# A change to a kernel

A Trainium2 kernel in Tile. Each change is traced through the code before it is run; then its result is given, and at the end why.

## The inputs

From the reference program:

~~~python
kernel_name = 'mk_xattn_ffn_d1_seqx_r4_fa3e8d'
~~~

The reference program's inputs, by name, type and shape:

~~~text
x: float32 [8, 256, 512]
fside_S2_0: float32 [256]
ctx_2048: float32 [8, 256, 512]
L0_xattn_k: float32 [32, 512]
L0_ffn_gate_w: float32 [8, 512]
L0_ffn_shared_wg: float32 [704, 512]
L0_ffn_shared_wu: float32 [704, 512]
L0_ffn_shared_wd: float32 [512, 704]
L0_ffn_exp_wg: float32 [8, 352, 512]
L0_ffn_exp_wu: float32 [8, 352, 512]
L0_ffn_exp_wd: float32 [8, 512, 352]
~~~

## The kernel

This version passes the check below.

~~~python
from contextlib import ExitStack
import concourse.bass as bass
import concourse.tile as tile
from concourse import mybir
from concourse.masks import make_identity
from concourse._compat import with_exitstack
F32 = mybir.dt.float32
I32 = mybir.dt.int32
AF = mybir.ActivationFunctionType
ALU = mybir.AluOpType
AX = mybir.AxisListType
PE = mybir.EngineType.PE
P = 128
B, D, L = 8, 256, 512
NH = 8
H = D // NH
NT = 16
R = D // NT
NTOK = NT * P
NLB = L // P
NCHUNK = 4
TPC = NT // NCHUNK
TC = TPC * P
NEXP = 8
FF = 352
F_TILES = [(0, 128), (128, 128), (256, 96)]
SFF = 2 * FF
NSF = 6
LAST = SFF % P
NGU = 2 * NLB * FF
NWD = len(F_TILES) * L
NBLK = 2 * NTOK // P + NEXP - 1
CPE = NTOK // P
NSURE = NBLK - 3
Q = 32
NQ = P // Q
EPS = 1e-5
WARM = 6
SCALE = 2.5
@with_exitstack
def tile_xattn_moe(
    ctx: ExitStack,
    tc: tile.TileContext,
    x: bass.AP,
    cT: bass.AP,
    toep: bass.AP,
    skip: bass.AP,
    gwT: bass.AP,
    sgu: bass.AP,
    sd: bass.AP,
    egu: bass.AP,
    ed: bass.AP,
    out: bass.AP,
):
    nc = tc.nc
    V, G, A, T, S = nc.vector, nc.gpsimd, nc.scalar, nc.tensor, nc.sync
    ctx.enter_context(tc.manual_schedule())
    PS = bass.MemoryType.PSUM
    def pool(name, bufs=1, stack=ctx, **kw):
        return stack.enter_context(tc.tile_pool(name=name, bufs=bufs, **kw))
    shared_scope, conv_scope, ps_scope = ExitStack(), ExitStack(), ExitStack()
    const = pool("const")
    small = pool("small", 2)
    dram = pool("dram", space=bass.MemoryType.DRAM)
    rows = pool("rows", 4)
    shp = pool("shp", stack=shared_scope)
    cvp = pool("cvp", 3, stack=conv_scope, side="right")
    ps_cv = pool("ps_cv", 3, stack=ps_scope, space=PS)
    ps_gu = pool("ps_gu", 3, stack=ps_scope, space=PS)
    ps_tp = pool("ps_tp", 2, stack=ps_scope, space=PS)
    x1, x2, ctxT, tzs = {}, {}, {}, {}
    def load_tile(t):
        if t < NT:
            x1[t] = cvp.tile([P, L], F32, tag="x1", name=f"x1_{t}")
            S.dma_start(out=x1[t], in_=x[t])
            ctxT[t] = cvp.tile([P, NLB, B, R], F32, tag="ctx", name=f"ctxT_{t}", bufs=6)
            S.dma_start(out=ctxT[t], in_=cT[t])
    def load_residual(t):
        if t < NT:
            x2[t] = shp.tile([P, L], F32, tag="x2", name=f"x2_{t}", bufs=10)
            S.dma_start(out=x2[t], in_=x[t])
    def load_toeplitz(h):
        if h < H:
            tzs[h] = cvp.tile([P, L], F32, tag="tz", name=f"tz_{h}", bufs=4)
            S.dma_start(out=tzs[h], in_=toep[h])
    load_tile(0)
    load_toeplitz(0)
    load_tile(1)
    load_toeplitz(1)
    ones = const.tile([P, P], F32, name="ones")
    G.memset(ones, 1.0)
    filler = rows.tile([P, 2 * P], F32, tag="xg", name="filler")
    G.memset(filler, 0.0)
    ident = const.tile([P, P], F32, name="ident")
    make_identity(nc, ident)
    skip_sb = const.tile([P, D], F32, name="skip_sb")
    S.dma_start(out=skip_sb, in_=skip.partition_broadcast(P))
    gw_sb = const.tile([P, NLB, 32], F32, name="gw_sb")
    G.memset(gw_sb, 0.0)
    S.dma_start(out=gw_sb[:, :, :NEXP], in_=gwT.rearrange("(k p) e -> p k e", p=P))
    load_tile(2)
    load_toeplitz(2)
    rank = const.tile([P, NEXP], F32, name="rank")
    base = const.tile([P, NEXP], F32, name="base")
    for e in range(NEXP):
        G.memset(rank[:, e : e + 1], float(NEXP - e))
        G.memset(base[:, e : e + 1], float(NTOK * e))
    upper = const.tile([P, P], F32, name="upper")
    G.memset(upper, 1.0)
    G.affine_select(
        out=upper,
        in_=upper,
        pattern=[[1, P]],
        compare_op=ALU.is_gt,
        fill=0.0,
        base=0,
        channel_multiplier=-1,
    )
    def iota(name, n, step, mult, base=0, dtype=F32):
        t = const.tile([P, n], dtype, name=name)
        G.iota(
            t,
            pattern=[[step, n]],
            base=base,
            channel_multiplier=mult,
            allow_small_or_imprecise_dtypes=True,
        )
        return t
    tokoff = iota("tokoff", NT, P, 1, base=-NTOK)
    lane = iota("lane", 1, 0, 1)
    blockno = iota("blockno", NBLK, 1, 0)
    thresh = iota("thresh", CPE, P, 0)
    quarter = const.tile([P, 1], F32, name="quarter")
    for q in range(NQ):
        G.memset(quarter[q * Q : (q + 1) * Q], float(q))
    place = const.tile([P, NEXP], F32, name="place")
    G.tensor_copy(place, base)
    xn_d = dram.tile([NTOK + P, L], F32, name="xn_d")
    xv_d = [dram.tile([P, L], F32, name=f"xv_d{t}") for t in range(NT)]
    NCOL = NEXP * CPE
    table = dram.tile([P * NCOL, 2], F32, name="table")
    zero = rows.tile([P, L], F32, tag="xg", name="zero")
    G.memset(zero, 0.0)
    S.dma_start(out=table.rearrange("(p c) f -> p (c f)", p=P), in_=zero[:, : 2 * NCOL])
    S.dma_start(out=xn_d[NTOK:, :], in_=zero)
    S.dma_start(out=out[NTOK:, :], in_=zero)
    wsh = shp.tile([P, NLB, 2 * SFF], F32, name="wsh")
    wshd = shp.tile([P, NSF, L], F32, name="wshd")
    def load_shared():
        S.dma_start(out=wsh, in_=sgu)
        S.dma_start(
            out=wshd[:, : NSF - 1], in_=sd[: (NSF - 1) * P].rearrange("(t p) d -> p t d", p=P)
        )
        for half in range(2):
            S.dma_start(
                out=wshd[half * LAST : (half + 1) * LAST, NSF - 1], in_=sd[(NSF - 1) * P :]
            )
    def stats(mv, n, src):
        st = small.tile([P, V.BN_STATS_DIM], F32, tag="st", name=f"st{n}")
        V.bn_stats(st, src)
        V.bn_aggr(mv, st)
    def rstd_of(mvs, n, m):
        r = small.tile([P, m], F32, tag="rstd", name=f"rstd{n}")
        V.tensor_scalar_add(r, mvs[:, :m, 1], EPS)
        A.activation(r, r, AF.Sqrt)
        V.reciprocal(r, r)
        nb = small.tile([P, 2], F32, tag="nb", name=f"nb{n}")
        V.scalar_tensor_tensor(nb[:, :m], mvs[:, :m, 0], -1.0, r, ALU.mult, ALU.mult)
        return [(r[:, i : i + 1], nb[:, i : i + 1]) for i in range(m)]
    def normed(xn, src, rb):
        A.activation(xn, src, AF.Identity, scale=rb[0], bias=rb[1])
    def transposed(dst, src, n):
        pt = ps_tp.tile([P, NLB, P], F32, tag="tp", name=f"pt{n}")
        for k in range(NLB):
            T.transpose(pt[:, k, :], src[:, k * P : (k + 1) * P], ident)
        A.copy(dst, pt)
    vT, convT, xfT, xn1, xn2 = {}, {}, {}, {}, {}
    def make_vT(t):
        vT[t] = cvp.tile([P, NLB, B, R], F32, tag="vT", name=f"vT_{t}")
        transposed(vT[t].rearrange("p k b r -> p k (b r)"), xn1.pop(t), f"v_{t}")
    xq = {}
    def quarters(key, rows_d):
        xq[key] = cvp.tile([P, NQ, P], F32, tag="xq", name=f"xq_{key[0]}{key[1]}", bufs=3)
        for q in range(NQ):
            S.dma_start(
                out=xq[key][q * Q : (q + 1) * Q],
                in_=rows_d[:, q * P : (q + 1) * P].rearrange("(c b) m -> b c m", b=Q),
            )
    def squares_T(dst, key):
        V.transpose(
            dst.rearrange("p k (c b) -> p c k b", b=Q),
            xq.pop(key).rearrange("p c (k a) -> p c k a", a=Q),
        )
    def first_norm(t, rb):
        xn = cvp.tile([P, NQ, NLB, Q], F32, tag="xn1", name=f"xn1_{t}", bufs=2)
        normed(xn, x1.pop(t).rearrange("p (k s a) -> p s k a", s=NQ, a=Q), rb)
        A.dma_start(out=xv_d[t], in_=xn.rearrange("p s k a -> p (s k a)"))
    def square_vT(t):
        vT[t] = cvp.tile([P, NLB, B, R], F32, tag="vT", name=f"vT_{t}")
        squares_T(vT[t].rearrange("p k b r -> p k (b r)"), ("v", t))
    def second_norm(t, rb):
        xn = cvp.tile([P, L], F32, tag="xn2", name=f"xn2_{t}", bufs=2)
        normed(xn, x2[t], rb)
        A.dma_start(out=xn_d[t * P : (t + 1) * P, :], in_=xn)
        if t < NT - 1:
            return
        xn2[t] = cvp.tile([P, NLB, NQ, Q], F32, tag="xn1", name="xn2_kqa", bufs=2)
        A.copy(xn2[t], xn.rearrange("p (q k a) -> p k q a", q=NQ, a=Q))
    def xfT_of(t):
        c, i = divmod(t, TPC)
        if i == 0:
            xfT[c] = shp.tile([P, NLB, TPC, P], F32, tag="xfT", name=f"xfT_{c}", bufs=2)
        return xfT[c][:, :, i, :]
    def square_xfT(t):
        squares_T(xfT_of(t), ("f", t))
    def make_xfT(t):
        transposed(xfT_of(t), xn2.pop(t).rearrange("p k q a -> p (k q a)"), f"f_{t}")
    kvs = {}
    def head_cols(h):
        t, hh = divmod(h, 2)
        return t, slice(hh * NH, (hh + 1) * NH)
    def make_kv(h):
        if h >= H:
            return
        t, cols = head_cols(h)
        kv = cvp.tile([P, NLB, B, NH, NH], F32, tag="kv", name=f"kv_{h}")
        for mb in range(NLB):
            G.tensor_tensor(
                kv[:, mb],
                vT[t][:, mb, :, cols].unsqueeze(2).to_broadcast([P, B, NH, NH]),
                ctxT[t][:, mb, :, cols].unsqueeze(3).to_broadcast([P, B, NH, NH]),
                ALU.mult,
            )
        kvs[h] = kv
    def conv_products(h):
        kv, tz = kvs.pop(h), tzs.pop(h)
        pss = []
        for lb in range(NLB):
            ps = ps_cv.tile([P, B, NH, NH], F32, tag="cv", name=f"cv_{h}_{lb}")
            for mb in range(lb + 1):
                T.matmul(
                    ps.rearrange("p b j i -> p (b j i)"),
                    lhsT=tz[:, (lb - mb) * P : (lb - mb + 1) * P],
                    rhs=kv[:, mb].rearrange("p b j i -> p (b j i)"),
                    start=(mb == 0),
                    stop=(mb == lb),
                )
            yield ps
    def weigh(h, lb, ps):
        t, cols = head_cols(h)
        if h % 2 == 0 and lb == 0:
            convT[t] = cvp.tile([P, NLB, B, R], F32, tag="conv", name=f"convT_{t}")
        prod = cvp.tile([P, B, NH, NH], F32, tag="prod", name=f"prod_{h}_{lb}", bufs=2)
        V.tensor_tensor(
            prod,
            ps,
            ctxT[t][:, lb, :, cols].unsqueeze(2).to_broadcast([P, B, NH, NH]),
            ALU.mult,
        )
        V.tensor_reduce(convT[t][:, lb, :, cols], prod, AX.X, ALU.add)
    skips, sums = {}, {}
    BY_HEAD = "p k b (h i) -> p (k b h) i"
    def skip_products(t):
        if t >= NT:
            return
        s = cvp.tile([P, NLB, B, R], F32, tag="skip", name=f"skip_{t}")
        G.tensor_tensor(s, vT[t], ctxT[t], ALU.mult)
        flat = s.rearrange("p k b r -> p (k b) r")
        G.tensor_tensor(
            flat,
            flat,
            skip_sb[:, t * R : (t + 1) * R].unsqueeze(1).to_broadcast([P, NLB * B, R]),
            ALU.mult,
        )
        skips[t] = s
    def skip_sum(t):
        if t >= NT:
            return
        sums[t] = small.tile([P, NLB * B * 2], F32, tag="w", name=f"w_{t}")
        V.tensor_reduce(sums[t], skips[t].rearrange(BY_HEAD, i=NH), AX.X, ALU.add)
    def skip_spread(t):
        if t >= NT:
            return
        G.tensor_tensor(
            skips[t].rearrange(BY_HEAD, i=NH),
            ctxT[t].rearrange(BY_HEAD, i=NH),
            sums.pop(t).unsqueeze(2).to_broadcast([P, NLB * B * 2, NH]),
            ALU.mult,
        )
    def add_skip(t):
        V.tensor_tensor(convT[t], convT[t], skips.pop(t), ALU.add)
    res = {}
    def residual_T(t):
        pt = ps_tp.tile([P, NLB, P], F32, tag="tp", name=f"ptr_{t}")
        for k in range(NLB):
            T.transpose(pt[:, k, :], convT[t][:, k].rearrange("p b r -> p (b r)"), ident)
        res[t] = pt
    def add_residual(t):
        V.tensor_tensor(x2[t], x2[t], res.pop(t).rearrange("p k l -> p (k l)"), ALU.add)
    lg, plT, picks = {}, {}, {}
    scatters = []
    def route_logits(c):
        pl = ps_tp.tile([P, TC], F32, tag="tp", name=f"pl_{c}")
        for k in range(NLB):
            T.matmul(
                pl[32 * k : 32 * (k + 1)],
                lhsT=gw_sb[:, k, :],
                rhs=xfT[c][:, k].rearrange("p i t -> p (i t)"),
                start=True,
                stop=True,
            )
        lg[c] = small.tile([P, TC], F32, tag="lg", name=f"lg_{c}")
        A.copy(lg[c], pl)
    def route_T(c):
        plT[c] = ps_tp.tile([P, TPC, P], F32, tag="tp", name=f"plT_{c}")
        for i in range(TPC):
            T.transpose(plT[c][:, i, :], lg[c][:, i * P : (i + 1) * P], ident)
    shape = [P, TPC, NEXP]
    def along(t):
        return t.unsqueeze(2).to_broadcast(shape)
    def route_pick(c):
        def rt(name, s=shape, dtype=F32):
            return small.tile(s, dtype, tag=name, name=f"{name}_{c}")
        logit = rt("logit")
        V.tensor_reduce(
            logit,
            plT.pop(c).rearrange("p i (k e) -> p i e k", k=NLB)[:, :, :NEXP, :],
            AX.X,
            ALU.add,
        )
        score = rt("score")
        A.activation(score, logit, AF.Sigmoid)
        left, key, best = rt("left"), rt("key"), rt("best", [P, TPC])
        top, sel = [], []
        for n in range(2):
            src = left if n else score
            top.append(rt(f"top{n}", [P, TPC]))
            sel.append(rt(f"sel{n}"))
            V.tensor_reduce(top[n], src, AX.X, ALU.max)
            V.tensor_tensor(key, src, along(top[n]), ALU.is_equal)
            V.tensor_tensor(key, key, rank.unsqueeze(1).to_broadcast(shape), ALU.mult)
            V.tensor_reduce(best, key, AX.X, ALU.max)
            V.tensor_tensor(sel[n], key, along(best), ALU.is_equal)
            if n == 0:
                V.scalar_tensor_tensor(left, sel[0], -2.0, score, ALU.mult, ALU.add)
        den = rt("den", [P, TPC])
        V.tensor_tensor(den, top[0], top[1], ALU.add)
        V.tensor_scalar_add(den, den, 1e-20)
        V.reciprocal(den, den)
        V.tensor_scalar_mul(den, den, SCALE)
        entry = rt("entry", [P, TPC, 2, 2])
        for n in range(2):
            V.tensor_copy(entry[:, :, n, 0], tokoff[:, c * TPC : (c + 1) * TPC])
            V.tensor_tensor(entry[:, :, n, 1], top[n], den, ALU.mult)
        mask = rt("mask", [P, TPC + 1, NEXP])
        V.memset(mask[:, TPC], 0.0)
        V.tensor_tensor(mask[:, :TPC], sel[0], sel[1], ALU.add)
        before = rt("before", [P, TPC + 1, NEXP])
        V.memset(before[:, 0], 0.0)
        for i in range(TPC):
            V.tensor_tensor(before[:, i + 1], before[:, i], mask[:, i], ALU.add)
        picks[c] = (sel, entry, mask, before)
    ranks = {}
    def route_ranks(c):
        _, _, mask, before = picks[c]
        ps = ps_tp.tile([P, TPC + 1, NEXP], F32, tag="tp", name=f"rk_{c}")
        T.matmul(
            ps.rearrange("p i e -> p (i e)"),
            lhsT=ones,
            rhs=before.rearrange("p i e -> p (i e)"),
            start=True,
            stop=False,
        )
        T.matmul(
            ps.rearrange("p i e -> p (i e)"),
            lhsT=upper,
            rhs=mask.rearrange("p i e -> p (i e)"),
            start=False,
            stop=True,
        )
        ranks[c] = ps
    def route_places(c):
        def rt(name, s=shape, dtype=F32):
            return small.tile(s, dtype, tag=name, name=f"{name}_{c}")
        sel, entry, _, _ = picks.pop(c)
        ps = ranks.pop(c)
        pos = rt("pos")
        V.tensor_tensor(
            pos, ps[:, :TPC], place.unsqueeze(1).to_broadcast(shape), ALU.add
        )
        V.tensor_tensor(place, place, ps[:, TPC], ALU.add)
        for n in range(2):
            at, to = rt("at"), rt(f"to{n}", [P, TPC], I32)
            V.tensor_tensor(at, pos, sel[n], ALU.mult)
            with nc.allow_low_precision(reason="whole numbers below 2**14"):
                V.tensor_reduce(to, at, AX.X, ALU.add)
            for i in range(TPC):
                ins = G.indirect_dma_start(
                    out=table,
                    out_offset=bass.IndirectOffsetOnAxis(ap=to[:, i : i + 1], axis=0),
                    in_=entry[:, i, n, :],
                    in_offset=None,
                    bounds_check=P * NCOL - 1,
                    oob_is_err=True,
                )
                tc.declare_no_dep(ins.ins, group="table", reason="no two rows have one place")
                tc.add_to_no_dep_group("table", ins.ins)
                scatters.append(ins)
    hTs = {}
    owed = []
    def up_step(c, ft):
        if ft == 0:
            hTs[c] = shp.tile([P, NSF, TC], F32, tag="hT", name=f"hT_{c}")
        rhs = [xfT[c][:, k].rearrange("p i t -> p (i t)") for k in range(NLB)]
        def product(n, m0, m):
            if n and c == NCHUNK - 1:
                ps = ps_cv.tile([P, TC], F32, tag="cv", name=f"gu{n}_{c}_{ft}")
            else:
                ps = ps_gu.tile([P, TC], F32, tag="gu", name=f"gu{n}_{c}_{ft}")
            for k in range(NLB):
                T.matmul(
                    ps, lhsT=wsh[:, k, m0 : m0 + m], rhs=rhs[k], start=(k == 0), stop=(k == NLB - 1)
                )
            return ps
        if ft < NSF - 1:
            w = P
            g = product(0, ft * 2 * P, P)
            u = product(1, ft * 2 * P + P, P)
        else:
            w = LAST
            g = product(0, ft * 2 * P, 2 * w)
            u = g[w:]
        sg = shp.tile([P, TC], F32, tag="sg", name=f"sg_{c}_{ft}", bufs=2)
        A.activation(sg[:w], g[:w], AF.Sigmoid)
        def rest():
            V.tensor_tensor(sg[:w], sg[:w], g[:w], ALU.mult)
            if ft < NSF - 1:
                V.tensor_tensor(hTs[c][:, ft, :], sg, u, ALU.mult)
                return
            for half in range(2):
                V.tensor_tensor(
                    by_half(hTs[c][half * w : (half + 1) * w, ft], half),
                    by_half(sg[:w], half),
                    by_half(u, half),
                    ALU.mult,
                )
        owed.append(rest)
    def by_half(a, half):
        return a.rearrange("p (i h t) -> p i h t", h=2, t=P)[:, :, half]
    pair = []
    def down_step(c, i):
        t = c * TPC + i
        if i % 2 == 0:
            ps = ps_gu.tile([P, L], F32, tag="gu", name=f"dn_{t}")
        else:
            ps = ps_tp.tile([P, L], F32, tag="tp", name=f"dn_{t}")
        for ft in range(NSF - 1):
            T.matmul(
                ps,
                lhsT=hTs[c][:, ft, i * P : (i + 1) * P],
                rhs=wshd[:, ft, :],
                start=(ft == 0),
                stop=False,
            )
        pair.append((t, ps))
        if i % 2 == 0:
            return
        for half, (tt, pp) in enumerate(pair):
            at = slice(half * LAST, (half + 1) * LAST)
            j = tt - c * TPC
            T.matmul(
                pp,
                lhsT=hTs[c][at, NSF - 1, j * P : (j + 1) * P],
                rhs=wshd[at, NSF - 1, :],
                start=False,
                stop=True,
            )
        ready = pair[:]
        pair.clear()
        def rest():
            for tt, pp in ready:
                V.tensor_tensor(x2[tt], pp, x2[tt], ALU.add)
                S.dma_start(out=out[tt * P : (tt + 1) * P, :], in_=x2[tt])
        owed.append(rest)
    steps = []
    for c in range(NCHUNK):
        steps += [(8 * c + 10, up_step, c, ft) for ft in range(NSF)]
        steps += [(8 * c + 10, down_step, c, i) for i in range(TPC)]
    def settle():
        while owed:
            owed.pop(0)()
    def block_experts():
        def g(name, s, dtype=F32):
            return const.tile(s, dtype, name=name)
        V.tensor_tensor(place, place, base, ALU.subtract)
        full = g("full", [P, NEXP, CPE])
        V.tensor_tensor(
            full,
            place.unsqueeze(2).to_broadcast([P, NEXP, CPE]),
            thresh.unsqueeze(1).to_broadcast([P, NEXP, CPE]),
            ALU.is_gt,
        )
        nblk = g("nblk", [P, NEXP])
        V.tensor_reduce(nblk, full, AX.X, ALU.add)
        V.tensor_scalar_max(nblk, nblk, 1.0)
        ends = g("ends", [P, NEXP])
        V.tensor_copy(ends[:, 0:1], nblk[:, 0:1])
        for e in range(1, NEXP):
            V.tensor_tensor(ends[:, e : e + 1], ends[:, e - 1 : e], nblk[:, e : e + 1], ALU.add)
        gap = g("gap", [P, NEXP])
        V.tensor_scalar(gap, nblk, -1.0, float(CPE), ALU.mult, ALU.add)
        full_k = [P, NBLK, NEXP - 1]
        past = g("past", full_k)
        V.tensor_tensor(
            past,
            blockno.unsqueeze(2).to_broadcast(full_k),
            ends[:, : NEXP - 1].unsqueeze(1).to_broadcast(full_k),
            ALU.is_ge,
        )
        ek = g("ek", [P, NBLK], I32)
        with nc.allow_low_precision(reason="whole numbers below 8"):
            V.tensor_reduce(ek, past, AX.X, ALU.add)
        V.tensor_tensor(
            past, past, gap[:, : NEXP - 1].unsqueeze(1).to_broadcast(full_k), ALU.mult
        )
        col = g("col", [P, NBLK])
        V.tensor_reduce(col, past, AX.X, ALU.add)
        V.tensor_tensor(col, col, blockno, ALU.add)
        pick = g("pick", [P, NBLK])
        V.tensor_scalar(pick, col, lane, None, ALU.is_equal)
        used = g("used", [P, 1], I32)
        V.tensor_copy(used, ends[:, NEXP - 1 :])
        return ek, pick, used
    def load_table():
        tab = const.tile([P, P, 2], F32, name="tab")
        ins = S.dma_start(
            out=tab.rearrange("p b f -> p (b f)"),
            in_=table.rearrange("(p b) f -> p (b f)", b=P),
        )
        for s in scatters:
            tc.add_manual_dep(
                ins.ins,
                s.ins.name,
                mybir.DependencyInfo(mybir.DependencyClass.Sync, mybir.DependencyReason.DATA),
                reason="the table's rows come from all of them",
            )
        return tab
    def slots(tab, pick):
        def g(name, s, dtype=F32):
            return const.tile(s, dtype, name=name)
        by_quarter = g("by_quarter", [P, NQ, NQ, Q])
        V.tensor_copy(
            by_quarter,
            tab[:, :, 0]
            .rearrange("p (c b) -> p c b", b=Q)
            .unsqueeze(2)
            .to_broadcast([P, NQ, NQ, Q]),
        )
        ps = ps_tp.tile([P, 2 + NQ, NBLK], F32, tag="tp", name="slots_ps")
        for f in range(2):
            T.matmul(ps[:, f, :], lhsT=tab[:, :, f], rhs=pick, start=True, stop=True)
        for c in range(NQ):
            T.matmul(
                ps[:, 2 + c, :],
                lhsT=by_quarter[:, c].rearrange("p q b -> p (q b)"),
                rhs=pick,
                start=True,
                stop=True,
            )
        spare = g("spare", [P, NBLK])
        V.tensor_scalar(spare, ps[:, 0, :], 0.0, lane, ALU.is_equal, ALU.mult)
        row = g("row", [P, NBLK], I32)
        V.scalar_tensor_tensor(row, ps[:, 0, :], float(NTOK), spare, ALU.add, ALU.add)
        gate = g("gate", [P, NBLK])
        V.tensor_copy(gate, ps[:, 1, :])
        src = g("src", [P, NQ, NBLK], I32)
        for c in range(NQ):
            V.tensor_scalar_add(spare, ps[:, 2 + c, :], float(NTOK))
            V.tensor_scalar(src[:, c], spare, float(NQ), quarter, ALU.mult, ALU.add)
        return src, row, gate
    def first_norms(ts):
        mv = small.tile([P, 2, V.BN_AGGR_DIM], F32, tag="mv", name=f"mvp_{ts[0]}")
        for n, t in enumerate(ts):
            stats(mv[:, n, :], f"p_{t}", x1[t])
        r = rstd_of(mv, f"p_{ts[0]}", len(ts))
        for n, t in enumerate(ts):
            xn1[t] = cvp.tile([P, L], F32, tag="xn1", name=f"xn1_{t}", bufs=2)
            normed(xn1[t], x1.pop(t), r[n])
    first_norms([0])
    warm = ps_gu.tile([P, 2 * P], F32, tag="gu", name="warm")
    for _ in range(WARM):
        T.matmul(warm, lhsT=ones, rhs=filler, start=True, stop=True)
    make_vT(0)
    make_kv(0)
    first_norms([1])
    skip_products(0)
    make_kv(1)
    todo = iter(steps)
    done = 0
    def step():
        nonlocal done
        _, f, *a = next(todo)
        f(*a)
        done += 1
    for h in range(H):
        t, odd = divmod(h, 2)
        load_toeplitz(h + 3)
        if not odd:
            load_tile(t + 3)
            load_residual(t)
        if h == 3:
            load_shared()
        settle()
        pss = list(conv_products(h))
        weigh(h, 0, pss[0])
        ns, rs = [], None
        if odd:
            mvs = small.tile([P, 2, V.BN_AGGR_DIM], F32, tag="mv", name=f"mv_{h}")
            if t > 0:
                add_residual(t - 1)
                stats(mvs[:, len(ns), :], f"2_{t}", x2[t - 1])
                ns.append(("xn2", t - 1))
            if t + 2 < NT:
                stats(mvs[:, len(ns), :], f"1_{t}", x1[t + 2])
                ns.append(("xn1", t + 2))
            rs = rstd_of(mvs, f"_{h}", len(ns))
        else:
            if t > 0:
                add_skip(t - 1)
        weigh(h, 1, pss[1])
        if not odd and t > 0:
            if t + 1 < NT:
                square_vT(t + 1)
            if t > 1:
                square_xfT(t - 2)
        for (tag, tt), rb in sorted(zip(ns, rs or ()), key=lambda n: n[0]):
            (second_norm if tag == "xn2" else first_norm)(tt, rb)
        for tag, tt in sorted(ns):
            if tag == "xn1":
                quarters(("v", tt), xv_d[tt])
            else:
                quarters(("f", tt), xn_d[tt * P : (tt + 1) * P, :])
        c, r = divmod(h - 10, 8)
        if c >= 0:
            if r == 2:
                route_pick(c)
            if r == 4:
                route_places(c)
        weigh(h, 2, pss[2])
        if odd or h == 0:
            skip_sum(t + odd)
        weigh(h, 3, pss[3])
        if h == 0:
            make_vT(1)
        if not odd:
            skip_spread(t)
        make_kv(h + 2)
        if not odd:
            skip_products(t + 1)
        while done < min((h - 9) * 5 // 4, len(steps)) and steps[done][0] <= h:
            step()
        if not odd and t > 0:
            residual_T(t - 1)
        if c >= 0:
            if r == 0:
                route_logits(c)
            if r == 1:
                route_T(c)
            if r == 3:
                route_ranks(c)
    last_t, last_c = NT - 1, NCHUNK - 1
    settle()
    add_skip(last_t)
    square_xfT(last_t - 1)
    step()
    residual_T(last_t)
    settle()
    add_residual(last_t)
    mvs = small.tile([P, 2, V.BN_AGGR_DIM], F32, tag="mv", name="mv_last")
    stats(mvs[:, 0, :], "2_last", x2[last_t])
    second_norm(last_t, rstd_of(mvs, "_last", 1)[0])
    step()
    make_xfT(last_t)
    conv_scope.close()
    wgu_pool = pool("wgu", side="right", reuse_waits="tile")
    wgu_sb = wgu_pool.tile([P, NEXP, NGU], F32, name="wgu_sb")
    for e in range(NEXP):
        S.dma_start(out=wgu_sb[:, e], in_=egu[e])
    step()
    assert done == len(steps) - NSF - TPC
    route_logits(last_c)
    settle()
    step()
    route_T(last_c)
    route_pick(last_c)
    settle()
    step()
    route_ranks(last_c)
    route_places(last_c)
    ek, pick, used = block_experts()
    tab = load_table()
    settle()
    for _ in range(3):
        step()
        settle()
    src, row, gate = slots(tab, pick)
    step()
    settle()
    xn_q = xn_d.rearrange("t (q l) -> (t q) l", q=NQ)
    xgs, xTs, eks = {}, {}, {}
    def gather(k):
        if k >= NBLK:
            return
        xgs[k] = rows.tile([P, NQ, P], F32, tag="xg", name=f"xg_{k}")
        for c in range(NQ):
            G.indirect_dma_start(
                out=xgs[k][:, c, :],
                out_offset=None,
                in_=xn_q,
                in_offset=bass.IndirectOffsetOnAxis(ap=src[:, c, k : k + 1], axis=0),
                bounds_check=(NTOK + P) * NQ - 1,
                oob_is_err=True,
            )
    def load_ek(k):
        if k < NBLK:
            eks[k] = nc.values_load(
                ek[0:1, k : k + 1], engines=[PE], min_val=0, max_val=min(k, NEXP - 1),
                skip_runtime_bounds_check_because="a block's expert is a count of at most seven",
            )
    def block_T(k):
        if k >= NBLK:
            return
        xTs[k] = rows.tile([P, NLB, NQ, Q], F32, tag="xT", name=f"xT_{k}", bufs=3)
        V.transpose(
            xTs[k].rearrange("p k c b -> p c k b"),
            xgs.pop(k).rearrange("p c (k a) -> p c k a", a=Q),
        )
    AHEAD = 2
    for k in range(AHEAD + 2):
        gather(k)
    for k in range(AHEAD):
        load_ek(k)
    for k in range(TPC):
        step()
        settle()
        if k <= AHEAD:
            block_T(k)
    ps_scope.close()
    shared_scope.close()
    wd_pool = pool("wd", reuse_waits="tile")
    wd_sb = wd_pool.tile([P, NEXP, NWD], F32, name="wd_sb")
    for e in range(NEXP):
        wde = wd_sb[:, e].rearrange("p (t d) -> p t d", d=L)
        S.dma_start(
            out=wde[:, 0:2, :], in_=ed[e, 0 : 2 * P].rearrange("(t p) d -> p t d", p=P)
        )
        S.dma_start(out=wde[: FF - 2 * P, 2, :], in_=ed[e, 2 * P : FF])
    blk = pool("blk", 3, reuse_waits="tile")
    ps_b = pool("ps_b", 2, space=PS, reuse_waits="tile")
    NF = len(F_TILES)
    hs, hTb = {}, {}
    def block_up(k, last):
        n = min(k + 1, NEXP)
        ps = ps_b.tile([P, 2, L], F32, tag="up", name=f"up_{k}")
        wk = wgu_sb[:, :n].rearrange("p e f -> p (e f)")
        for m in range(2):
            for j in range(NLB):
                T.matmul(
                    ps[:, m, :FF],
                    lhsT=xTs[k][:, j].rearrange("p c b -> p (c b)"),
                    rhs=wk[:, bass.ds(eks[k] * NGU + (m * NLB + j) * FF, FF)],
                    start=(j == 0),
                    stop=(j == NLB - 1),
                )
        hk = blk.tile([P, FF], F32, tag="h", name=f"h_{k}")
        A.activation(hk, ps[:, 0, :FF], AF.Sigmoid)
        V.tensor_tensor(hk, hk, ps[:, 0, :FF], ALU.mult)
        xTs.pop(k)
        if not last:
            V.tensor_tensor(hk, hk, ps[:, 1, :FF], ALU.mult)
            hs[k] = hk
            return
        hp = blk.tile([P, NF, NQ, Q], F32, tag="hp", name=f"hp_{k}", bufs=1)
        for q0, q1, n in ((0, NQ - 1, NF), (NQ - 1, NQ, NF - 1)):
            squares = slice(q0 * NF * Q, (q0 * NF + (q1 - q0) * n) * Q)
            V.tensor_tensor(
                hp[:, :n, q0:q1].rearrange("p t q a -> p q t a"),
                hk[:, squares].rearrange("p (q t a) -> p q t a", t=n, a=Q),
                ps[:, 1, squares].rearrange("p (q t a) -> p q t a", t=n, a=Q),
                ALU.mult,
            )
        hs[k] = hp
    def last_hT(k):
        hp = hs.pop(k).rearrange("p t q a -> p (t q a)")
        pt = ps_b.tile([P, NF, P], F32, tag="dn", name=f"hT_ps_{k}")
        hT = blk.tile([P, NF, NQ, Q], F32, tag="hT", name=f"hTb_{k}")
        for ft, (f0, fw) in enumerate(F_TILES):
            T.transpose(pt[:fw, ft], hp[:, f0 : f0 + fw], ident)
        A.copy(hT[:, : NF - 1].rearrange("p t c b -> p t (c b)"), pt[:, : NF - 1])
        V.tensor_copy(hT[:fw, NF - 1].rearrange("p c b -> p (c b)"), pt[:fw, NF - 1])
        hTb[k] = hT
    def block_hT(k):
        hk = hs.pop(k)
        hT = blk.tile([P, NF, NQ, Q], F32, tag="hT", name=f"hTb_{k}")
        for c in range(NQ):
            for q in range(NQ):
                n = min(NF, FF // Q - q * NF)
                V.transpose(
                    hT[q * Q : (q + 1) * Q, :n, c],
                    hk[c * Q : (c + 1) * Q, q * NF * Q : (q * NF + n) * Q].rearrange(
                        "p (t a) -> p t a", a=Q
                    ),
                )
        hTb[k] = hT
    def block_down(k):
        n = min(k + 1, NEXP)
        ps = ps_b.tile([P, L], F32, tag="dn", name=f"y_{k}")
        wk = wd_sb[:, :n].rearrange("p e f -> p (e f)")
        hT = hTb.pop(k)
        for ft, (_, fw) in enumerate(F_TILES):
            T.matmul(
                ps,
                lhsT=hT[:fw, ft].rearrange("p c b -> p (c b)"),
                rhs=wk[:fw, bass.ds(eks[k] * NWD + ft * L, L)],
                start=(ft == 0),
                stop=(ft == NF - 1),
            )
        y = blk.tile([P, L], F32, tag="y", name=f"ys_{k}", bufs=3)
        A.activation(y, ps, AF.Copy, scale=gate[:, k : k + 1])
        G.indirect_dma_start(
            out=out,
            out_offset=bass.IndirectOffsetOnAxis(ap=row[:, k : k + 1], axis=0),
            in_=y,
            in_offset=None,
            bounds_check=NTOK + P - 1,
            oob_is_err=True,
            compute_op=ALU.add,
        )
    def blocks(first, end):
        for k in range(first, end):
            if k + AHEAD < end:
                load_ek(k + AHEAD)
                if k > first:
                    block_T(k + AHEAD)
            if k + AHEAD + 2 < end:
                gather(k + AHEAD + 2)
            if k < end - 1:
                block_up(k, False)
                block_hT(k)
                if k - 2 >= first:
                    block_down(k - 2)
            else:
                block_down(k - 2)
                block_up(k, True)
                block_down(k - 1)
                last_hT(k)
                block_down(k)
    more = nc.values_load(
        used[0:1, 0:1], min_val=NEXP, max_val=NBLK,
        skip_runtime_bounds_check_because="the rows fill at most so many blocks",
    )
    blocks(0, NSURE)
    with tc.If(more > NSURE):
        for k in range(NSURE, NBLK):
            gather(k)
        for k in range(NSURE, NBLK):
            block_T(k)
            if k < NSURE + AHEAD:
                load_ek(k)
        blocks(NSURE, NBLK)
def _laid_out(a):
    import numpy as np
    def by_quarter(w):
        return w.reshape(NQ, NLB, Q, -1).transpose(1, 0, 2, 3).reshape(L, -1)
    toep = np.zeros((H, P, L), np.float32)
    for p in range(P):
        toep[:, p, p:] = a["L0_xattn_k"][:, : L - p]
    x = a["x"].reshape(B, NT, R, L).transpose(1, 0, 2, 3).reshape(NT, P, L)
    c = a["ctx_2048"].reshape(B, NT, R, NLB, P)
    g, u = a["L0_ffn_shared_wg"].T, a["L0_ffn_shared_wu"].T
    cols = [w[:, f : f + P] for f in range(0, SFF, P) for w in (g, u)]
    sgu = np.concatenate(cols, axis=1)
    sgu = by_quarter(sgu).reshape(NLB, P, 2 * SFF).transpose(1, 0, 2)
    gu = np.stack([a["L0_ffn_exp_wg"], a["L0_ffn_exp_wu"]], axis=1)
    gu = gu.reshape(NEXP, 2, FF, NQ, NLB, Q).transpose(0, 3, 5, 1, 4, 2)
    nf = len(F_TILES)
    squares = [q * nf + t for t in range(nf) for q in range(NQ) if q * nf + t < FF // Q]
    order = [s * Q + a for s in squares for a in range(Q)]
    return {
        "x": x,
        "cT": c.transpose(1, 4, 3, 0, 2),
        "toep": toep,
        "skip": a["fside_S2_0"],
        "gwT": by_quarter(a["L0_ffn_gate_w"].T),
        "sgu": sgu,
        "sd": a["L0_ffn_shared_wd"].T,
        "egu": gu.reshape(NEXP, P, NGU),
        "ed": a["L0_ffn_exp_wd"].transpose(0, 2, 1)[:, order],
    }
def kernel(**inputs):
    import numpy as _np
    import concourse.bacc as _bacc
    from concourse.bass_utils import run_bass_kernel_spmd as _run
    given = _laid_out({n: _np.asarray(v) for n, v in inputs.items()})
    nc = _bacc.Bacc("TRN2", target_bir_lowering=False, num_devices=1)
    arrays, args = {}, []
    for name, a in given.items():
        a = _np.ascontiguousarray(a)
        arrays[f"in_{name}_dram"] = a
        args.append(
            nc.dram_tensor(
                f"in_{name}_dram", a.shape, mybir.dt.from_np(a.dtype), kind="ExternalInput"
            ).ap()
        )
    args.append(nc.dram_tensor("out_0_dram", (NTOK + P, L), F32, kind="ExternalOutput").ap())
    with tile.TileContext(nc) as tc:
        tile_xattn_moe(tc, *args)
    r = _run(nc, [arrays], core_ids=[0])
    o = r.results[0]["out_0_dram"][:NTOK].reshape(NT, B, R, L)
    return _np.ascontiguousarray(o.transpose(1, 0, 2, 3)).reshape(B, D, L)
~~~

## The check

Each version is built for the chip and then run in the instruction-level simulator with its race detector on. The run must end, and the outputs must be finite and agree with the reference within bounds. A version can fail by a data race, a semaphore race, a deadlock, NaN or inf, wrong values, a read of memory that it has not written, or a refusal by the build. The simulator fills memory that was never written with NaN and refuses most reads of bytes that still belong to an earlier tile. Tile gives a tile its slot at its first write; tiles of one tag take their slots in the order in which the code first writes them, while other ready work may be reordered; a deadlock over slots is found when the kernel is built.

## Change 1, to the kernel above

~~~diff
--- before.py
+++ after.py
@@ -34,7 +34,18 @@
 NSURE = NBLK - 3
 Q = 32
 NQ = P // Q
+HP = P // 2
+SIN, SOUT = (0, 1, 0, 1), (0, 1, 1, 0)
+BIN = (2, 3, 0, 1)
+STRAIGHT, TURNED, BOTH = (6, 7, 2, 3, 2, 5, 4), (4, 5, 3, 2), (0, 1, 0)
+TZ = (
+    [(d, d - 1) for d in STRAIGHT] + [(d - 1, d) for d in TURNED] + [(d, d) for d in BOTH]
+)
+NTZ = len(TZ) * HP
+TZ_AT = {(0, 3): 0, (2, 3): 2, (0, 1): 3, (0, 2): 5, (1, 3): 7, (1, 2): 9}
+TZ_AB, TZ_BA = 11, 12
 EPS = 1e-5
+CTXBUFS, TZBUFS = 5, 3
 WARM = 6
 SCALE = 2.5
 @with_exitstack
@@ -42,6 +53,7 @@
     ctx: ExitStack,
     tc: tile.TileContext,
     x: bass.AP,
+    xv: bass.AP,
     cT: bass.AP,
     toep: bass.AP,
     skip: bass.AP,
@@ -65,23 +77,22 @@
     rows = pool("rows", 4)
     shp = pool("shp", stack=shared_scope)
     cvp = pool("cvp", 3, stack=conv_scope, side="right")
-    ps_cv = pool("ps_cv", 3, stack=ps_scope, space=PS)
-    ps_gu = pool("ps_gu", 3, stack=ps_scope, space=PS)
+    ps_acc = pool("ps_acc", 6, stack=ps_scope, space=PS)
     ps_tp = pool("ps_tp", 2, stack=ps_scope, space=PS)
     x1, x2, ctxT, tzs = {}, {}, {}, {}
     def load_tile(t):
         if t < NT:
             x1[t] = cvp.tile([P, L], F32, tag="x1", name=f"x1_{t}")
-            S.dma_start(out=x1[t], in_=x[t])
-            ctxT[t] = cvp.tile([P, NLB, B, R], F32, tag="ctx", name=f"ctxT_{t}", bufs=6)
+            S.dma_start(out=x1[t], in_=xv[t])
+            ctxT[t] = cvp.tile([P, NLB + 2, B, R], F32, tag="ctx", name=f"ctxT_{t}", bufs=CTXBUFS)
             S.dma_start(out=ctxT[t], in_=cT[t])
     def load_residual(t):
-        if t < NT:
-            x2[t] = shp.tile([P, L], F32, tag="x2", name=f"x2_{t}", bufs=10)
+        if 0 <= t < NT:
+            x2[t] = shp.tile([P, L], F32, tag="x2", name=f"x2_{t}", bufs=9)
             S.dma_start(out=x2[t], in_=x[t])
     def load_toeplitz(h):
         if h < H:
-            tzs[h] = cvp.tile([P, L], F32, tag="tz", name=f"tz_{h}", bufs=4)
+            tzs[h] = cvp.tile([P, NTZ], F32, tag="tz", name=f"tz_{h}", bufs=TZBUFS)
             S.dma_start(out=tzs[h], in_=toep[h])
     load_tile(0)
     load_toeplitz(0)
@@ -99,7 +110,6 @@
     G.memset(gw_sb, 0.0)
     S.dma_start(out=gw_sb[:, :, :NEXP], in_=gwT.rearrange("(k p) e -> p k e", p=P))
     load_tile(2)
-    load_toeplitz(2)
     rank = const.tile([P, NEXP], F32, name="rank")
     base = const.tile([P, NEXP], F32, name="base")
     for e in range(NEXP):
@@ -225,27 +235,59 @@
         t, cols = head_cols(h)
         kv = cvp.tile([P, NLB, B, NH, NH], F32, tag="kv", name=f"kv_{h}")
         for mb in range(NLB):
+            at = BIN.index(mb)
             G.tensor_tensor(
                 kv[:, mb],
-                vT[t][:, mb, :, cols].unsqueeze(2).to_broadcast([P, B, NH, NH]),
-                ctxT[t][:, mb, :, cols].unsqueeze(3).to_broadcast([P, B, NH, NH]),
+                vT[t][:, at, :, cols].unsqueeze(2).to_broadcast([P, B, NH, NH]),
+                ctxT[t][:, at, :, cols].unsqueeze(3).to_broadcast([P, B, NH, NH]),
                 ALU.mult,
             )
         kvs[h] = kv
     def conv_products(h):
-        kv, tz = kvs.pop(h), tzs.pop(h)
-        pss = []
-        for lb in range(NLB):
-            ps = ps_cv.tile([P, B, NH, NH], F32, tag="cv", name=f"cv_{h}_{lb}")
-            for mb in range(lb + 1):
-                T.matmul(
-                    ps.rearrange("p b j i -> p (b j i)"),
-                    lhsT=tz[:, (lb - mb) * P : (lb - mb + 1) * P],
-                    rhs=kv[:, mb].rearrange("p b j i -> p (b j i)"),
-                    start=(mb == 0),
-                    stop=(mb == lb),
+        kv, tz = kvs.pop(h).rearrange("p k b j i -> p k (b j i)"), tzs.pop(h)
+        pss = [
+            ps_acc.tile([P, B, NH, NH], F32, tag="acc", name=f"cv_{h}_{lb}") for lb in range(NLB)
+        ]
+        banks = [ps.rearrange("p b j i -> p (b j i)") for ps in pss]
+        begun = [False] * NLB
+        def product(lb, mb, at, rows, cols, stop, start=False):
+            w = cols.stop - cols.start
+            T.matmul(
+                banks[lb][cols],
+                lhsT=tz[rows, at * HP : at * HP + w],
+                rhs=kv[rows, mb],
+                start=start or not begun[lb],
+                stop=stop,
+            )
+            begun[lb] = True
+        whole, upper, lower = slice(0, P), slice(0, HP), slice(HP, P)
+        half = (upper, lower)
+        def below(lb, mbs):
+            for mb in mbs:
+                product(lb, mb, TZ_AT[mb, lb], whole, whole, mb == lb - 1)
+        def diagonal():
+            for b0 in range(0, NLB, 2):
+                for lb in (b0, b0 + 1):
+                    if lb > 0:
+                        at = TZ_BA if SOUT[lb] else TZ_AB
+                        product(lb, lb, at, half[SIN[lb]], whole, False)
+                        continue
+                    for n in range(2):
+                        product(0, 0, TZ_AB + n, upper, half[n], n == 0, True)
+            for lb in range(NLB):
+                product(
+                    lb, lb, TZ_AB, half[1 - SIN[lb]], half[1 - SOUT[lb]], lb == 0 or h == 0 and lb < 3
                 )
-            yield ps
+        if h == 0:
+            for mb, lb in ((0, 1), (0, 2), (0, 3), (1, 2), (1, 3)):
+                product(lb, mb, TZ_AT[mb, lb], whole, whole, False)
+            diagonal()
+            product(3, 2, TZ_AT[2, 3], whole, whole, True)
+        else:
+            diagonal()
+            for lb in range(1, NLB):
+                below(lb, range(lb))
+        return pss
     def weigh(h, lb, ps):
         t, cols = head_cols(h)
         if h % 2 == 0 and lb == 0:
@@ -254,7 +296,7 @@
         V.tensor_tensor(
             prod,
             ps,
-            ctxT[t][:, lb, :, cols].unsqueeze(2).to_broadcast([P, B, NH, NH]),
+            ctxT[t][:, 2 + lb, :, cols].unsqueeze(2).to_broadcast([P, B, NH, NH]),
             ALU.mult,
         )
         V.tensor_reduce(convT[t][:, lb, :, cols], prod, AX.X, ALU.add)
@@ -264,7 +306,7 @@
         if t >= NT:
             return
         s = cvp.tile([P, NLB, B, R], F32, tag="skip", name=f"skip_{t}")
-        G.tensor_tensor(s, vT[t], ctxT[t], ALU.mult)
+        G.tensor_tensor(s, vT[t], ctxT[t][:, :NLB], ALU.mult)
         flat = s.rearrange("p k b r -> p (k b) r")
         G.tensor_tensor(
             flat,
@@ -277,13 +319,17 @@
         if t >= NT:
             return
         sums[t] = small.tile([P, NLB * B * 2], F32, tag="w", name=f"w_{t}")
-        V.tensor_reduce(sums[t], skips[t].rearrange(BY_HEAD, i=NH), AX.X, ALU.add)
+        s = skips[t].rearrange(BY_HEAD, i=NH)
+        n = 2 * B * 2
+        V.tensor_reduce(sums[t][:, :n], s[:, n:], AX.X, ALU.add)
+        V.tensor_reduce(sums[t][HP:, n:], s[:HP, :n], AX.X, ALU.add)
+        V.tensor_reduce(sums[t][:HP, n:], s[HP:, :n], AX.X, ALU.add)
     def skip_spread(t):
         if t >= NT:
             return
         G.tensor_tensor(
             skips[t].rearrange(BY_HEAD, i=NH),
-            ctxT[t].rearrange(BY_HEAD, i=NH),
+            ctxT[t][:, 2:].rearrange(BY_HEAD, i=NH),
             sums.pop(t).unsqueeze(2).to_broadcast([P, NLB * B * 2, NH]),
             ALU.mult,
         )
@@ -413,10 +459,7 @@
             hTs[c] = shp.tile([P, NSF, TC], F32, tag="hT", name=f"hT_{c}")
         rhs = [xfT[c][:, k].rearrange("p i t -> p (i t)") for k in range(NLB)]
         def product(n, m0, m):
-            if n and c == NCHUNK - 1:
-                ps = ps_cv.tile([P, TC], F32, tag="cv", name=f"gu{n}_{c}_{ft}")
-            else:
-                ps = ps_gu.tile([P, TC], F32, tag="gu", name=f"gu{n}_{c}_{ft}")
+            ps = ps_acc.tile([P, TC], F32, tag="acc", name=f"gu{n}_{c}_{ft}")
             for k in range(NLB):
                 T.matmul(
                     ps, lhsT=wsh[:, k, m0 : m0 + m], rhs=rhs[k], start=(k == 0), stop=(k == NLB - 1)
@@ -451,7 +494,7 @@
     def down_step(c, i):
         t = c * TPC + i
         if i % 2 == 0:
-            ps = ps_gu.tile([P, L], F32, tag="gu", name=f"dn_{t}")
+            ps = ps_acc.tile([P, L], F32, tag="acc", name=f"dn_{t}")
         else:
             ps = ps_tp.tile([P, L], F32, tag="tp", name=f"dn_{t}")
         for ft in range(NSF - 1):
@@ -587,7 +630,7 @@
             xn1[t] = cvp.tile([P, L], F32, tag="xn1", name=f"xn1_{t}", bufs=2)
             normed(xn1[t], x1.pop(t), r[n])
     first_norms([0])
-    warm = ps_gu.tile([P, 2 * P], F32, tag="gu", name="warm")
+    warm = ps_acc.tile([P, 2 * P], F32, tag="acc", name="warm")
     for _ in range(WARM):
         T.matmul(warm, lhsT=ones, rhs=filler, start=True, stop=True)
     make_vT(0)
@@ -604,14 +647,16 @@
         done += 1
     for h in range(H):
         t, odd = divmod(h, 2)
-        load_toeplitz(h + 3)
+        load_toeplitz(h + 2)
         if not odd:
             load_tile(t + 3)
+            load_residual(t - 1)
+        elif t == NT - 1:
             load_residual(t)
         if h == 3:
             load_shared()
         settle()
-        pss = list(conv_products(h))
+        pss = conv_products(h)
         weigh(h, 0, pss[0])
         ns, rs = [], None
         if odd:
@@ -868,15 +913,35 @@
             if k < NSURE + AHEAD:
                 load_ek(k)
         blocks(NSURE, NBLK)
+def _orders():
+    import numpy as np
+    l = np.arange(L).reshape(NLB, 2, HP)
+    ins = [l[mb, ::-1] if SIN[mb] else l[mb] for mb in BIN]
+    outs = [l[lb, ::-1] if SOUT[lb] else l[lb] for lb in range(NLB)]
+    return [np.concatenate(o).reshape(L) for o in (ins, outs)]
 def _laid_out(a):
     import numpy as np
     def by_quarter(w):
         return w.reshape(NQ, NLB, Q, -1).transpose(1, 0, 2, 3).reshape(L, -1)
-    toep = np.zeros((H, P, L), np.float32)
-    for p in range(P):
-        toep[:, p, p:] = a["L0_xattn_k"][:, : L - p]
+    _, outs = _orders()
+    a = {n: v[..., outs] if v.shape[-1] == L and n != "L0_xattn_k" else v for n, v in a.items()}
+    a["L0_ffn_shared_wd"], a["L0_ffn_exp_wd"] = (
+        a["L0_ffn_shared_wd"][outs],
+        a["L0_ffn_exp_wd"][:, outs],
+    )
+    ins = np.argsort(outs)[_orders()[0]]
+    lag = np.arange(HP)[None, :] - np.arange(HP)[:, None]
+    padded = np.concatenate([np.zeros((H, P), np.float32), a["L0_xattn_k"]], axis=1)
+    toep = np.concatenate(
+        [
+            np.concatenate([padded[:, P + d * HP + lag] for d in above_below], axis=1)
+            for above_below in TZ
+        ],
+        axis=2,
+    )
     x = a["x"].reshape(B, NT, R, L).transpose(1, 0, 2, 3).reshape(NT, P, L)
-    c = a["ctx_2048"].reshape(B, NT, R, NLB, P)
+    c = a["ctx_2048"].reshape(B, NT, R, L)
+    c = np.concatenate([c[..., ins], c[..., 2 * P :]], axis=-1).reshape(B, NT, R, NLB + 2, P)
     g, u = a["L0_ffn_shared_wg"].T, a["L0_ffn_shared_wu"].T
     cols = [w[:, f : f + P] for f in range(0, SFF, P) for w in (g, u)]
     sgu = np.concatenate(cols, axis=1)
@@ -888,6 +953,7 @@
     order = [s * Q + a for s in squares for a in range(Q)]
     return {
         "x": x,
+        "xv": x[..., ins],
         "cT": c.transpose(1, 4, 3, 0, 2),
         "toep": toep,
         "skip": a["fside_S2_0"],
@@ -916,5 +982,5 @@
     with tile.TileContext(nc) as tc:
         tile_xattn_moe(tc, *args)
     r = _run(nc, [arrays], core_ids=[0])
-    o = r.results[0]["out_0_dram"][:NTOK].reshape(NT, B, R, L)
+    o = r.results[0]["out_0_dram"][:NTOK, _np.argsort(_orders()[1])].reshape(NT, B, R, L)
     return _np.ascontiguousarray(o.transpose(1, 0, 2, 3)).reshape(B, D, L)
~~~

### Trace

1. Hunks in order.
- Constants: `HP`=64, `SIN`, `SOUT`, `BIN`, `TZ` (7+4+3 = 14 column blocks), `NTZ`=896, `TZ_AT`, `TZ_AB`=11, `TZ_BA`=12, `CTXBUFS`=5, `TZBUFS`=3.
- New input `xv`.
- `ps_cv`(3) and `ps_gu`(3) merge into `ps_acc`(6), tag `acc`.
- Loads: `x1` from `xv`; `ctx` has 6 blocks, 5 slots; `x2` 9 slots; `tz` 896 columns, 3 slots.
- Prologue `load_toeplitz(2)` removed.
- `make_kv` indexes by `BIN.index(mb)`.
- `conv_products`: four `acc` banks, half-row and half-column matmuls.
- `weigh` reads `ctxT[:, 2 + lb]`; `skip_products` reads `[:NLB]`; `skip_sum` becomes three reduces; `skip_spread` reads `[2:]`.
- `up_step`, `down_step`, `warm` move to `acc`.
- Loop: `tz` two ahead, `x2` one tile behind.
- Host reordering of L on input and output.

2. Layout. Call the 64-wide halves of L h0..h7. `outs`: block0 (h0,h1), block1 (h3,h2), block2 (h5,h4), block3 (h6,h7). `ins`: position0 = block2 (h4,h5), position1 = block3 (h7,h6), position2 = block0 (h0,h1), position3 = block1 (h3,h2). `argsort(outs)[ins]` inverts `outs`, so `xv` is in `ins` order. `ctxT` blocks 0..3 are `ins`; blocks 4,5 are `c[..., 2 * P :]`, out blocks 2,3. `ctxT[:, 2:]` is (h0,h1),(h3,h2),(h5,h4),(h6,h7), equal to `outs`. `BIN.index(mb)` gives 2,3,0,1, so kv0 (h0,h1), kv1 (h3,h2), kv2 (h4,h5), kv3 (h7,h6). The norm is indifferent to the order of L; gate and up weights end in L and are permuted, the down weights are permuted on their L axis.

3. Off-diagonal weights. A `TZ` entry (a,b) holds lag-block d=a on rows 0..63 and d=b on rows 64..127; d must be out half minus in half.
- (0,3): column h6 needs (6,5), h7 (7,6): `TZ[0],[1]` = (6,5),(7,6).
- (2,3): h6 needs (2,1), h7 (3,2): `TZ[2],[3]`.
- (0,1): h3 (3,2), h2 (2,1): `TZ[3],[4]`.
- (0,2): h5 (5,4), h4 (4,3): `TZ[5],[6]`.
- (1,3): rows h3,h2; h6 (3,4), h7 (4,5): `TZ[7],[8]`.
- (1,2): h5 (2,3), h4 (1,2): `TZ[9],[10]`.
All six match. `padded` indices run from 128−63 = 65 to 128+448+63 = 639 of 640.

4. Diagonal weights. `TZ[11..13]` = 0,1,0 on both row halves.
- lb0: upper h0 to h0 (d0) and to h1 (d1); lower h1 to partitions 64..127, d0.
- lb1: `SIN`=1, lower h2, `TZ_BA` (1,0) to (h3,h2); then upper h3 to `half[0]` = h3, d0.
- lb2: upper h4, (1,0) to (h5,h4); lower h5 to the upper half, d0.
- lb3: lower h6, `TZ_AB` (0,1) to (h6,h7); upper h7 to the lower half.
The causal triangle is complete; negative lags read zeros.

5. `start` flags. Bank 0 gets `start=True` twice, on partitions 0..63 and 64..127. The Trainium skill, PSUM — Partial Sum Buffer, says a first matmul clears bits only in the quadrants it writes, so the second leaves the first alone. The third write, `start=False`, adds on 64..127 where bits are set. Banks 1..3 begin with a `whole`-column matmul in both branches (`diagonal` for h>0, `(0,1),(0,2),(0,3)` for h=0), so every partition is started before any add. At h=0 bank 3 ends with `(2,3)`, covering mb 0,1,3,2.

6. Do two row tiles write one bank together? That page states that two TensorE writes from different row tiles of one tiling mode into one bank × quadrant raise the collision error; Tile gives two TensorE instructions queue order only. Sequence of `diagonal()`, U = rows 0..63, L = rows 64..127:
1. U → bank0[0:64]
2. U → bank0[64:128]
3. L → bank1 whole
4. U → bank2 whole
5. L → bank3 whole
6. L → bank0[64:128]
7. U → bank1[0:64]
8. L → bank2[0:64]
9. U → bank3[64:128]
Cross-tile pairs on one bank and quadrants: 2–6, 3–7, 4–8, 5–9. No wait stands between them. The Trainium skill, TensorE: Matmul & The Clock Gate, says matmuls start and end in program order. Between 2 (U) and 6 (L): 4 is U and uses the array cells of 2, so 4 starts after 2, and 6 follows 4. Between 3 (L) and 7 (U): 5 is L whole. Between 4 (U) and 8 (L): 7 is U on columns 0..63, the quadrants 8 writes. Between 5 (L) and 9 (U): 6 is L on columns 64..127, the quadrants 9 writes. Each pair is separated by a matmul on the earlier one's cells. Whether the race detector credits this chain, rather than demanding a semaphore or a full-row matmul, the Trainium skill does not say. The full-row matmuls that follow occupy both row halves and cannot run beside a half tile. This stays the open risk.

7. `acc` slots, 6+2 = 8 banks. Per h: `settle()` emits owed readers, then four `cv` tiles, freed by `weigh`. Steps number at most two per h, each up step at most two tiles, four in all, held until the next `settle`. Trip: up, up (4 held); next h `settle` puts their readers first on VectorE, so `cv` tiles wait only on earlier VectorE work. Within an h, `cv`(4) plus 4 step tiles exceed 6, but all `weigh` calls precede the steps. An even `dn` split from its pair across h holds one slot: 1+4 = 5 ≤ 6, and `cv` waits on nothing later. First writes within `diagonal` follow bank order 0..3; at h=0 they go 1,2,3,0 into free slots. No cycle.

8. `tz`, 3 slots: at h, `tz_{h+2}` takes the slot of `tz_{h-1}`, read in the previous trip. `ctx`, 5 slots: `load_tile(t + 3)` at h=2t reuses `ctx_{t-2}`, last read at h=2t−3. `x2`, 9 slots: `x2_t` loads at h=2t+2, used by `add_residual` at 2t+3; `x2_15` at h=31. `x2_9` loads at h=20 and needs `x2_0`. `done` reaches (h−9)·5//4: 7 at h=15 (down 0), 8 at h=16 (down 1), stored by `settle` at h=17. `x2_13` at h=28 needs `x2_4`: step 17 at h=24 (18), stored at h=25. `x2_15` needs `x2_6`: step 19 at h=25, stored at 26. All precede their loads on the Sync queue.

9. SBUF in the conv phase: `ctx` 15 KiB against 12, `tz` 10.5 against 8, `x2` −2: +3.5 KiB. `shp`: 22+12+18+16+12+4 = 84; `cvp`: 6+15+10.5+6+6+4+4+24+6+4+6 = 91.5; `rows` 14, with `const` and `small` near 17.6: about 207.1 of 208 KiB. The later phase (`wgu_sb` 88 KiB) shrinks by 2.

10. `skip_sum`: groups of 16 columns per block, n=32. Out blocks 0,1 take `s[:, n:]` (positions 2,3), same halves. Out blocks 2,3, (h5,h4),(h6,h7), take positions 0,1 with halves swapped: `[HP:]` from `[:HP]` gives h4,h7; `[:HP]` from `[HP:]` gives h5,h6. Correct, and all 64 columns are written. Each reduce has one SBUF input, so the two-input start rule does not apply.

11. Weighing. Values, start flags, slots and space close. The riskiest new access is the U/L pairs on one `acc` bank in `diagonal()`, separated by the intervening same-cell matmuls produced by `for lb in (b0, b0 + 1)` and the alternating `SIN`. If the detector rejects that, a bank conflict comes first; a refusal of bank 0's group flags is a lesser chance. The forecast is a pass.

Verdict before the run: it passes the check (chance of passing: 62 in 100).

### Result

The version failed with a data race.

~~~text
PsumBankConflict: PSUM bank conflict (core 0): PE WRITE(cv_0_0_228) and the earlier PE WRITE(cv_0_0_228) both use PSUM bank 3, partitions 64-95, and nothing orders them: the earlier instruction is PE instruction #17 and engine PE is only synchronized with PE instructions through #10. PSUM collision: two Tensor Engine matmuls from different row tiles (stationary operands at SBUF partitions 0 and 64, tiling mode 64x64) write the same PSUM bank quadrant (partitions 64-127 and 64-127) without ordering. The PE array runs different row tiles of one tiling mode concurrently; on trn2 this is NRT error 1004 (PSUM_COLLISION) at 4 or more fp32 columns per matmul and silently wrong sums at 1-2 columns.
Prior Instruction I-238 :  PE Matmult out=[dt.float32@cv_0_0_228_set+32768:[[512, 64], [1, 512]]] in=[dt.float32@kv_0_197_set:[[2048, 64], [1, 512]], dt.float32@tz_0_84_set+768:[[896, 64], [1, 64]]] start_tensor_calc=True stop_tensor_calc=False tile_size=(64, 64) tile_position=(0, 64) 
Current Instruction I-242 :  PE Matmult out=[dt.float32@cv_0_0_228_set+32768:[[512, 64], [1, 512]]] in=[dt.float32@kv_0_197_set+131072:[[2048, 64], [1, 512]], dt.float32@tz_0_84_set+58048:[[896, 64], [1, 64]]] start_tensor_calc=False stop_tensor_calc=True tile_size=(64, 64) tile_position=(64, 64)  update:S[PE_49]+=11
~~~

## Trying a fix

Step 6 left this open: its pair 2–6 is I-238 (rows 0) and I-242 (rows 64), mode 64x64, in `cv_0_0_228`, partitions 64-127; PE is synchronized only through #10. Pairs 3–7, 4–8, 5–9 share the slip. A repair must keep two row halves off one quadrant.

~~~diff
--- before.py
+++ after.py
@@ -38,7 +38,7 @@
 SIN, SOUT = (0, 1, 0, 1), (0, 1, 1, 0)
 BIN = (2, 3, 0, 1)
-STRAIGHT, TURNED, BOTH = (6, 7, 2, 3, 2, 5, 4), (4, 5, 3, 2), (0, 1, 0)
+STRAIGHT, TURNED = (6, 7, 2, 3, 2, 5, 4), (4, 5, 3, 2)
 TZ = (
-    [(d, d - 1) for d in STRAIGHT] + [(d - 1, d) for d in TURNED] + [(d, d) for d in BOTH]
+    [(d, d - 1) for d in STRAIGHT] + [(d - 1, d) for d in TURNED] + [(0, 1), (1, 0)]
 )
 NTZ = len(TZ) * HP
@@ -263,29 +263,15 @@
         whole, upper, lower = slice(0, P), slice(0, HP), slice(HP, P)
         half = (upper, lower)
-        def below(lb, mbs):
-            for mb in mbs:
-                product(lb, mb, TZ_AT[mb, lb], whole, whole, mb == lb - 1)
-        def diagonal():
-            for b0 in range(0, NLB, 2):
-                for lb in (b0, b0 + 1):
-                    if lb > 0:
-                        at = TZ_BA if SOUT[lb] else TZ_AB
-                        product(lb, lb, at, half[SIN[lb]], whole, False)
-                        continue
-                    for n in range(2):
-                        product(0, 0, TZ_AB + n, upper, half[n], n == 0, True)
-            for lb in range(NLB):
-                product(
-                    lb, lb, TZ_AB, half[1 - SIN[lb]], half[1 - SOUT[lb]], lb == 0 or h == 0 and lb < 3
-                )
-        if h == 0:
-            for mb, lb in ((0, 1), (0, 2), (0, 3), (1, 2), (1, 3)):
-                product(lb, mb, TZ_AT[mb, lb], whole, whole, False)
-            diagonal()
-            product(3, 2, TZ_AT[2, 3], whole, whole, True)
-        else:
-            diagonal()
-            for lb in range(1, NLB):
-                below(lb, range(lb))
+        for b0 in range(0, NLB, 2):
+            both = (b0, b0 + 1)
+            for lb in both:
+                for mb in range(lb):
+                    product(lb, mb, TZ_AT[mb, lb], whole, whole, False)
+            for lb in both:
+                at = TZ_BA if SIN[lb] else TZ_AB
+                product(lb, lb, at, half[SIN[lb]], half[SOUT[lb]], lb == 0, lb == 0)
+            for lb in both:
+                at = TZ_AB if SIN[lb] else TZ_BA
+                product(lb, lb, at, whole, half[1 - SOUT[lb]], True, lb == 0)
         return pss
     def weigh(h, lb, ps):
~~~

Each bank now gets one half-row matmul, on its early output half; the late half takes one full-row matmul with `(1, 0)` or `(0, 1)` weights. Those two write disjoint quadrants, and `tz` shrinks to 832 columns. Banks 1 to 3 begin with whole matmuls; bank 0 starts each half once. The remaining risks are the group flags where `stop` covers half the partitions, full-row and half-row writes in one quadrant, and a later fault the first one hid. A pass is more likely. Chance of passing: 77 in 100.

The patched version stopped with an error in the simulator.

~~~text
RuntimeError: Attempt to read from psum tensor cv_0_1_229 but that data is in the middle of an accumulation group. 
~~~

### A second try, on top of the first

The run shows that the first fault is gone and that the first patch fell short in its group flags. The read of `cv_0_1_229` is `weigh` on bank 1. Its one whole matmul opens partitions 0 to 127 with `stop` false. The half-row matmul then writes partitions 64 to 127 with `stop` given as `lb == 0`, false here, and the full-row matmul closes only partitions 0 to 63. So 64 to 127 likely stay open, which fits bank 0: there both halves close, and its read comes first and was not refused. Banks 2 and 3 have the same slip, on 64 to 127 and 0 to 63. The last write to every partition has to carry `stop`, so the half-row matmul must always close its half.

~~~diff
--- before.py
+++ after.py
@@ -270,5 +270,5 @@
             for lb in both:
                 at = TZ_BA if SIN[lb] else TZ_AB
-                product(lb, lb, at, half[SIN[lb]], half[SOUT[lb]], lb == 0, lb == 0)
+                product(lb, lb, at, half[SIN[lb]], half[SOUT[lb]], True, lb == 0)
             for lb in both:
                 at = TZ_AB if SIN[lb] else TZ_BA
~~~

After the patch the half-row matmul closes `half[SOUT[lb]]` and the full-row one closes `half[1 - SOUT[lb]]`, in all four banks, and each is the last write to its partitions. Products and order stay as they were. The risks are a simulator that matches a group by its whole opened region, which would refuse the split close, and a later fault in the new slot counts or loads. A pass is likelier than not. Chance of passing: 80 in 100.

The patched version passed the check.

The simulator confirms both repairs together; the patched version was not run on a chip. It cures the conflict, keeps four half-row matmuls per head where the change had nine, and drops the `if h == 0` order. "A repair must keep two row halves off one quadrant": a wait between them would also serve. "share the slip": those three pairs have unlike tile sizes, and no run judged them. The printed code shows no further place to mend.

## Why change 1 failed

Two rules decide the case. The Trainium skill, PSUM — Partial Sum Buffer, leaves it to software to synchronize different row tiles on one bank × quadrant. Before the change each convolution product used all 128 rows, and the half-row pair in `down_step` writes two separate tiles.

The second rule comes from the simulator: in a bank that holds one accumulation group, partitions whose last write did not carry `stop` cannot be read. The change had this slip too, behind the first fault. At h=0, banks 1 and 2 are opened on all 128 partitions, and only `half[1 - SOUT[lb]]`, partitions 0 to 63, gets a `stop`. The old code ended each bank with a full-column product and `stop=(mb == lb)`.

An actual overlap gives error 1004 on a chip at 512 columns. Whether the three matmuls between the pair prevent the overlap was not run.

The trace in hindsight. Step 6 listed the failing pair, 2–6, and noted "No wait stands between them". It then argued it away: "4 is U and uses the array cells of 2, so 4 starts after 2, and 6 follows 4". That took an order of starts for the end of the earlier PSUM write. The rule that the step cited already made an unguarded pair a finding; step 11 named it the riskiest access and still forecast a pass.

Step 6 also treated four pairs alike. Only 2–6 is 64x64 on both sides, the "one tiling mode" case; 3–7, 4–8 and 5–9 pair a 128-column matmul with a 64-column one. The run stopped before those were judged, and the patched version has none of them.

Step 5 followed `start` through every bank but not `stop`. The same count per half, for the last write, would have shown banks 1 and 2 half open at h=0.

To carry over. When a change splits matmuls into half-row tiles, list rows, columns and bank for each one, and treat two different row tiles of one tile size writing the same bank quadrant as a race unless a wait or an explicit drain separates them. Matmuls standing between them in the PE queue are not a wait. Then check, in a bank that holds one accumulation group, for every 32-partition quadrant written, that its first write carries `start` and that its last write before the read carries `stop`.
